# A change to a kernel

A Trainium2 kernel in raw Bass. Each change is traced through the code before it is run; then its result is given, and at the end why.

## The inputs

From the reference program:

~~~python
kernel_name = 'mk_gps_d2_gnn_r32_e562d3'
~~~

The reference program's inputs, by name, type and shape:

~~~text
x: float32 [625, 256]
src: int32 [20000]
dst: int32 [20000]
L0_gnn_W_l: float32 [256, 256]
L0_gnn_W_r: float32 [256, 256]
L0_gnn_att: float32 [4, 64]
L0_gnn_bias: float32 [256]
L0_gnn_gamma: float32 [256]
L0_gnn_beta: float32 [256]
L0_mix_ln1_g: float32 [256]
L0_mix_ln1_b: float32 [256]
L0_mix_Wx: float32 [256, 256]
L0_mix_bx: float32 [256]
L0_mix_Wq: float32 [32, 4]
L0_mix_Wk: float32 [32, 4]
L0_mix_Wv: float32 [32, 32]
L0_mix_Wo: float32 [256, 256]
L0_mix_bo: float32 [256]
L0_mix_ln2_g: float32 [256]
L0_mix_ln2_b: float32 [256]
L0_mix_W1: float32 [256, 1024]
L0_mix_b1: float32 [1024]
L0_mix_W2: float32 [1024, 256]
L0_mix_b2: float32 [256]
L0_ffn_gate_w: float32 [256, 16]
L0_ffn_gate_b: float32 [16]
L0_ffn_w1: float32 [16, 256, 512]
L0_ffn_w2: float32 [16, 256, 512]
L0_ffn_w3: float32 [16, 512, 256]
L1_gnn_Wq: float32 [256, 256]
L1_gnn_bq: float32 [256]
L1_gnn_Wk: float32 [256, 256]
L1_gnn_bk: float32 [256]
L1_gnn_Wv: float32 [256, 256]
L1_gnn_bv: float32 [256]
L1_gnn_Wskip: float32 [256, 256]
L1_gnn_bskip: float32 [256]
L1_gnn_Wgate: float32 [1, 768]
L1_gnn_bgate: float32 [1]
L1_gnn_ln_w: float32 [256]
L1_gnn_ln_b: float32 [256]
L1_gnn_prelu_a: float32 []
L1_mix_kln_weight: float32 [8, 1, 32]
L1_mix_kln_bias: float32 [8, 1, 32]
L1_mix_vln_weight: float32 [8, 1, 32]
L1_mix_vln_bias: float32 [8, 1, 32]
L1_ffn_ln1_w: float32 [256]
L1_ffn_ln2_w: float32 [256]
L1_ffn_wq: float32 [256, 256]
L1_ffn_wk: float32 [128, 256]
L1_ffn_wv: float32 [128, 256]
L1_ffn_wo: float32 [256, 256]
L1_ffn_router_w: float32 [8, 256]
L1_ffn_w1: float32 [8, 682, 256]
L1_ffn_w2: float32 [8, 256, 682]
L1_ffn_w3: float32 [8, 682, 256]
~~~

## The kernel

This version passes the check below. Parts that the changes do not touch are left out, as marked.

~~~python
from contextlib import ExitStack
import numpy as np
import concourse.bass as bass
from concourse import mybir
ALU = mybir.AluOpType
ACT = mybir.ActivationFunctionType
AX = mybir.AxisListType
F32 = mybir.dt.float32
BF16 = mybir.dt.bfloat16
F32R = mybir.dt.float32r
FP16 = mybir.dt.float16
I32 = mybir.dt.int32
U32 = mybir.dt.uint32
N, D, E = 625, 256, 20000
P, T = 125, 5
K2 = D // 128
CHUNKS = [(0, 375, (0, 1, 2)), (375, 250, (3, 4))]
H = 4
HD = D // H
EC = E // P
G = 5
NG = EC // G
NBLK = 8
DH = D // NBLK
KR = 4
FF = 4 * D
NE0, HID0 = 16, 512
NE1, HID1 = 8, 682
BIG = 1e30
OH = N + 1
BANKS = 8
SINGLE = 6
LOWEST = -3e38
VW = 96
LATE = SINGLE + 2
ONEHOTS = (2, 1, 1)
BEHIND = LATE - sum(ONEHOTS)
assert BEHIND % 2 == 0 and len(ONEHOTS) == LATE - 5
EDGE_LINKS = 3
ROUNDS = [(0, 2), (2, 2), (4, 1)]
NODE_TILES = [(0, 1), (2, 3, 4), ()]
assert (NG - LATE) % 4 == 0 and LATE % 4 == 0 and NG - LATE > 8
VECS = [["att", "g_bias", "g_gamma", "g_beta", "ln1_g", "ln1_b", "bo", "ln2_g", "ln2_b", "b2"],
        ["bv", "bskip", "wg_skip", "wg_rst", "wg_diff", "ln_w", "ln_b", "kln_w", "kln_b", "vln_w", "vln_b",
         "rms1", "rms2"]]
V_GATEB = len(VECS[0]) * D
V_SIZE0 = V_GATEB + NE0
V_BGATE = len(VECS[1]) * D
V_PRELU = V_BGATE + 1
V_SIZE = V_PRELU + 1
FB_BX, FB_B1, FB_BQ, FB_BK, FB_SIZE = 0, 2, 10, 12, 14
WCOLS = [[("lr", 512), ("wx", 256), ("wo", 256), ("w1", FF), ("gate0", NE0)],
         [("gq", 256), ("gk", 256), ("gvs", 512), ("aq", 256), ("aqr", 256), ("ak", 256), ("akr", 256), ("av", 128),
          ("ao", 256), ("gate1", NE1)]]
WOFF, W_SIZES = {}, []
# ... lines 56 to 61 left out
SLOTS = 128
# ... lines 63 to 69 left out
def after(eng, sem, value):
    if not (isinstance(value, int) and value <= 0):
        eng.wait_ge(sem, value)
def block_steps(eng, nblk, step):
    for b in range(3):
        step(b, b % 2)
    pairs = (nblk - 3 - 4) // 2
    with eng.Fori(0, pairs) as i:
        step(i * 2 + 3, 1)
        step(i * 2 + 4, 0)
    for b in range(3 + 2 * pairs, nblk):
        step(b, b % 2)
def scores_written(which, g, j, b):
    if isinstance(g, int) and g < SINGLE:
        return 16 * (g * G + j) * (1 - which)
    odd = (b + j) % 2
    before = 16 * SINGLE * G * (1 - which) + 8 * (j - SINGLE * G + odd * (1 - 2 * which))
    return g * (8 * G) + before
class Chain:
    def __init__(self, eng, sem, base=0):
        self.eng, self.sem, self.base, self.n = eng, sem, base, 0
    def note(self, ins):
        self.n += 1
        return ins.then_inc(self.sem, 1)
    def fence(self):
        self.eng.wait_ge(self.sem, self.base + self.n)
    def link(self, ins):
        self.note(ins)
        self.fence()
ARENA = 18436
def build(nc, x_in, src_in, dst_in, dst_cols_in, vec0_in, vec1_in, fb_in, w0_in, w1_in, w2_in, mixw_in, exp0_in, exp0o_in,
          exp1_in, exp1o_in, exp1r_in, rope_in, out):
    ctx = ExitStack()
    with ctx:
        sems = {}
        def sem(name):
            if name not in sems:
                sems[name] = ctx.enter_context(nc.semaphore(name))
            return sems[name]
        def sb(name, shape, dt=F32):
            return ctx.enter_context(nc.sbuf_tensor(name, shape, dt))
        xl_tab = nc.dram_tensor("xl_tab", [N, D], F32).ap()
        xr_tab = nc.dram_tensor("xr_tab", [N, D], F32).ap()
        row_tab = [nc.dram_tensor(f"row_tab{i}", [N, D], F32).ap() for i in range(2)]
        slot_y = nc.dram_tensor("slot_y", [NBLK0 * SLOTS, D], F32).ap()
        pair_scores = [nc.dram_tensor(f"pair_scores{i}", [N * N, H], F32).ap() for i in range(2)]
# ... lines 116 to 149 left out
        before = sb("before", [P, P], BF16)
# ... lines 151 to 168 left out
        with nc.sbuf_tensor("arena", [128, ARENA], F32) as arena:
            pass
        late_pads = [sb("late_pad0", [128, G * D])]
        late_hi = sb("late_hi", [128, T, D], F32R)
# ... lines 173 to 179 left out
        at += 2 * G * OH
        ohT, xr_hi, xr_lo = late_ohT[0:P], late_hi[0:P], late_lo[0:P]
        dst_row = fc[0:P, :, :].rearrange("p k n -> p (k n)").bitcast(I32).rearrange("p (s n) -> p s n", s=2)
        xr_parts = [xr_hi, xr_lo]
        w2 = arena[:, at:at + FF // 128 * D].rearrange("p (k n) -> p k n", n=D)
        at += FF // 128 * D
# ... lines 186 to 217 left out
        banks = [ctx.enter_context(nc.psum_tensor(f"bank{b}", [128, 512], F32)) for b in range(BANKS)]
# ... lines 219 to 224 left out
        def V(layer, name):
            i = VECS[layer].index(name) * D
            return vec[:, i:i + D].unsqueeze(1).to_broadcast([P, T, D])
        def Vt(layer, name, width=D):
            i = VECS[layer].index(name) * D
            return vec[:, i:i + width]
        def W(name, k):
            o, c = WOFF[name]
            return wres[:, k, o:o + c]
        def got(eng, name):
            b, n, _ = ticket[name if isinstance(name, tuple) else (name,)]
            eng.wait_ge(full[b], n)
            return banks[b], free[b]
        def read_out(eng, *key):
            last = {}
            for name, (b, _, n) in ticket.items():
                if name[:len(key)] == key:
                    last[b] = max(last.get(b, 0), n)
            assert last, key
            for b, n in last.items():
                eng.wait_ge(free[b], n)
        def halves(k, off, w):
            return [(slice(q * HD, (q + 1) * HD), fq[q * HD:(q + 1) * HD, k, q, off:off + w]) for q in range(2)]
# ... lines 248 to 250 left out
        def chunks_upto(ns):
            found = []
            for c, (off, w, tiles) in enumerate(CHUNKS):
                tiles = [t for t in tiles if t < ns]
                if tiles:
                    found.append((c, off, len(tiles) * P, tiles))
            return found
        def runs(tiles):
            found = []
            for i, (m, rows) in enumerate(tiles):
                if found and found[-1][3] == rows:
                    found[-1][2] += 1
                else:
                    found.append([i, m, 1, rows])
            return found
        block = ctx.enter_context(nc.Block())
        @block.tensor
        def _(pe):
            def group(name):
                b = ring["at"] % ring["n"]
                ring["at"] += 1
                return bank_for(name, b)
            def bank_for(name, b):
                if uses[b]:
                    pe.wait_ge(free[b], uses[b])
                uses[b] += 1
                fulls[b] += 1
                ticket[name if isinstance(name, tuple) else (name,)] = (b, fulls[b], uses[b])
                return banks[b], full[b]
            def all_free():
                for b in range(BANKS):
                    pe.wait_ge(free[b], uses[b])
            def to_fm(name, src):
                for k in range(K2):
                    for c, (off, w, tiles) in enumerate(CHUNKS):
                        bank, done = group((name, k, c))
                        for t in tiles:
                            mm = pe.transpose(bank[:, t * P - off:t * P - off + P],
                                              src[:, t, k * 128:(k + 1) * 128], ident[0:P, 0:P])
                        mm.then_inc(done, 1)
            def linear_tm(name, f, rhs, width, ks=K2):
                for t in range(T):
                    bank, done = group((name, t))
                    for k in range(ks):
                        mm = pe.matmul(bank[0:P, 0:width], f[:, k, t * P:(t + 1) * P], rhs(k),
                                       start=(k == 0), stop=(k == ks - 1))
                    mm.then_inc(done, 1)
            def linear_fm(name, f, weights, m_tiles, ks=K2):
                for m in range(m_tiles):
                    for c, (off, w, _) in enumerate(CHUNKS):
                        bank, done = group((name, m, c))
                        for k in range(ks):
                            mm = pe.matmul(bank[:, 0:w], W(weights, k)[:, m * 128:(m + 1) * 128],
                                           f[:, k, off:off + w], start=(k == 0), stop=(k == ks - 1))
                        mm.then_inc(done, 1)
# ... lines 306 to 352 left out
                    pe.matmul(bank[:, 0:w], kvbd[:, m * 128:(m + 1) * 128], fd[0:32, 1, off:off + w],
                              start=True, stop=True).then_inc(done, 1)
            read_out(pe, "qkv")
            linear_tm("attn", fb_, lambda k: W("wo", k), D)
            pe.wait_ge(sem("h2"), 1)
            to_fm("h2T", ta)
            read_out(pe, "h2T")
            linear_fm("m1", fb_, "w1", FF // 128)
            read_out(pe, "m1")
            pe.wait_ge(sem("w2_in"), 16)
            linear_tm("m2", mlp, lambda k: w2[:, k, :], D, ks=FF // 128)
            REST = N - 512
            all_free()
            pe.wait_ge(sem("zero16"), 1)
            def zeros(first):
                for m in range(T):
                    pe.matmul(banks[m][0:P, 0:512], zero16[0:1, 0:P], zero16[0:1, 0:512], start=first, stop=not first,
                              skip_group_check=True)
                pe.matmul(banks[5][0:P, 0:4 * REST], zero16[0:1, 0:P], zero16[0:1, 0:4 * REST], start=first,
                          stop=not first, skip_group_check=True)
                return pe.matmul(banks[6][0:P, 0:REST], zero16[0:1, 0:P], zero16[0:1, 0:REST], start=first,
                                 stop=not first, skip_group_check=True)
            zeros(True)
            def count(s, columns):
                for j in columns:
                    for m in range(T):
                        lhsT = oh[:, s, 1, j, m * P:(m + 1) * P]
                        pe.matmul(banks[m][0:P, 0:512], lhsT, oh[:, s, 0, j, 0:512], start=False, stop=False,
                                  skip_group_check=True)
                        rest = banks[5][0:P, m * REST:(m + 1) * REST] if m < 4 else banks[6][0:P, 0:REST]
                        mm = pe.matmul(rest, lhsT, oh[:, s, 0, j, 512:N], start=False, stop=False,
                                       skip_group_check=True)
                return mm
            def count_group(g, s):
                pe.wait_ge(sem("onehot"), g + 1)
                count(s, range(G)).then_inc(sem("onehot_used"), 1)
            with pe.Fori(0, (LATE - BEHIND) // 2) as i:
                for s in range(2):
                    count_group(i * 2 + s, s)
            def late_group(g, b):
                s = b % 2
                pe.wait_ge(sem("onehotT"), g - (LATE - 1))
                for r, (first, n) in enumerate(ROUNDS):
                    after(pe, sem("xr_read"), g * len(ROUNDS) + (r - LATE * len(ROUNDS)))
                    for j in range(n):
                        for part in range(2):
                            for t in range(T):
                                mm = pe.matmul(banks[7][0:P, j * D:(j + 1) * D],
                                               ohT[:, s, t, (first + j) * P:(first + j + 1) * P],
                                               xr_parts[part][:, t, :], start=(part == 0 and t == 0),
                                               stop=(part == 1 and t == T - 1))
                    mm.then_inc(sem("xr_made"), 1)
                    if r == 0:
                        pe.wait_ge(sem("onehot"), g + (1 - BEHIND))
                    mm = count(s, range(first, first + n))
                mm.then_inc(sem("onehot_used"), 1)
            for b in range(4):
                late_group(LATE + b, b)
            with pe.Fori(LATE // 4 + 1, NG // 4) as i:
                for b in range(4):
                    late_group(i * 4 + b, b)
            for g in range(NG - BEHIND, NG):
                count_group(g, g % 2)
            zeros(False).then_inc(sem("counted"), 1)
            pe.wait_ge(sem("counts_out"), 1)
            def attend(name, scores, v_rows, tiles_of):
                ring["n"] = 6
                def turn(i):
                    pe.wait_ge(sem(name + "_prob"), i + 1)
                    for c, off, w, tiles in chunks_upto(tiles_of(steps[i][0])):
                        bank, done = group((name, "pT", i, c))
                        for t in tiles:
                            mm = pe.transpose(bank[0:P, t * P - off:t * P - off + P],
                                              prob[:, i % 3, t * P:(t + 1) * P], ident[0:P, 0:P])
                        mm.then_inc(done, 1)
                def sum_v(i):
                    m, h = steps[i]
                    b = 6 + m % 2
                    if h == 0 and uses[b]:
                        pe.wait_ge(free[b], uses[b])
                    read_out(pe, name, "pT", i)
                    for t in range(tiles_of(m)):
                        mm = pe.matmul(banks[b][0:P, h * 128:h * 128 + VW], probT[:, i % 3, t * P:(t + 1) * P],
                                       v_rows(t, h), start=(t == 0), stop=(t == tiles_of(m) - 1))
                    mm.then_inc(sem(name + "_sum"), 1)
                    if h == H - 1:
                        uses[b] += 1
                        ticket[(name, "agg", m)] = (b, 0, uses[b])
                if scores:
                    scores(0, *steps[0])
                for i in range(len(steps) + 3):
                    if i + 1 < len(steps) and scores:
                        scores(i + 1, *steps[i + 1])
                    if 2 <= i < len(steps) + 2:
                        turn(i - 2)
                    if i >= 3:
                        sum_v(i - 3)
                ring["n"] = BANKS
            attend("l0", None, lambda t, h: xlr[:, t, h * HD:h * HD + VW], all_tiles)
            def experts(name, nblk, units, w_in, w_out, n_out):
                nu = len(units)
                def row_nodes(b, s):
                    pe.wait_ge(sem(name + "_sel"), b + 1)
                    after(pe, sem(name + "_ids"), b)
                    for q in range(2 * T):
                        mm = pe.matmul(banks[7][:, 0:2], sel[:, s, q, :], node_id[:, q % T, :], start=(q == 0),
                                       stop=(q == 2 * T - 1))
                    mm.then_inc(sem(name + "_nodes"), 1)
                def turn_rows(b, s):
                    pe.wait_ge(sem(f"{name}_xs{s}"), (b - s) * 8 + 16)
                    after(pe, sem(name + "_xsT"), b)
                    for k in range(K2):
                        mm = pe.transpose(banks[0][:, k * 128:(k + 1) * 128], xs[:, s, k * 128:(k + 1) * 128],
                                          ident[:, :])
                    mm.then_inc(sem(name + "_turned"), 1)
# ... lines 468 to 480 left out
                def output(b, s):
                    pe.wait_ge(sem(name + f"_wout{s}"), ((b - s) * 8 + 16) * n_out)
                    pe.wait_ge(sem(name + "_mul"), b * nu + nu)
                    after(pe, sem(name + "_ycopied"), b - 1)
                    flat = [x for tiles in units for x in tiles]
                    for m, rows in flat:
                        mm = pe.matmul(banks[5 + s][:, 0:D], hid[0:rows, s, m, :], w_out(s, m), start=(m == 0),
                                       stop=(m == len(flat) - 1))
                    mm.then_inc(sem(name + "_out"), 1)
                def step(b, s):
                    if not (isinstance(b, int) and b + 2 >= nblk):
                        row_nodes(b + 2, s)
                    if not (isinstance(b, int) and b + 1 >= nblk):
                        turn_rows(b + 1, 1 - s)
                    hidden(b, s)
                    if not (isinstance(b, int) and b == 0):
                        output(b - 1, 1 - s)
# ... lines 498 to 503 left out
            def ranks(name, ne):
                pe.wait_ge(sem(name + "_picked"), 1)
                for what, m in (("rank", before), ("total", ones16)):
                    bank, done = group((name, what))
                    pe.matmul(bank[0:P, 0:T * NE0], m[:, :], pick16[:, :, :].rearrange("p t e -> p (t e)"),
                              start=True, stop=True).then_inc(done, 1)
# ... lines 510 to 527 left out
            def l1_scores(i, m, h):
                k = h // 2
                for c, (off, w, _) in enumerate(CHUNKS):
                    bank, done = group(("l1", "s", i, c))
                    pe.matmul(bank[0:P, 0:w], fc[:, k, m * P:(m + 1) * P], fq[:, k, h % 2, off:off + w],
                              start=True, stop=True).then_inc(done, 1)
# ... lines 534 to 557 left out
            def l2_scores(i, m, h):
                g = h // 2
                for c, off, w, _ in chunks_upto(m + 1):
                    bank, done = group(("l2", "s", i, c))
                    pe.matmul(bank[0:P, 0:w], fq[:, g, h % 2, m * P:(m + 1) * P], fc[:, g, off:off + w],
                              start=True, stop=True).then_inc(done, 1)
# ... lines 564 to 577 left out
        def _(dve):
            own = Chain(dve, sem("dve_own"))
            v = nc.vector
            def inverse_root(dst, src, times, plus):
                n = dst.shape[1]
                val, bits, sq = root[:, 0, 0:n], root[:, 1, 0:n], root[:, 2, 0:n]
                own.link(v.tensor_scalar(val, src, times, plus, ALU.mult, ALU.add))
                own.link(v.tensor_scalar(bits.bitcast(I32), val.bitcast(I32), 1, None, ALU.logical_shift_right))
                own.link(v.tensor_scalar(dst.bitcast(I32), bits.bitcast(I32), -1.0, float(0x5F3759DF), ALU.mult,
                                         ALU.add))
                for _ in range(3):
                    own.link(v.tensor_tensor(sq, dst, dst, ALU.mult))
                    own.link(v.scalar_tensor_tensor(sq, sq, -0.5, val, ALU.mult, ALU.mult))
                    own.link(v.scalar_tensor_tensor(dst, sq, 1.5, dst, ALU.add, ALU.mult))
            def layernorm(src, dst, eps, done, stats_of=range(T)):
                for t in stats_of:
                    own.note(v.bn_stats(stats[:, t, :], src[:, t, :]))
                own.fence()
                for t in range(T):
                    own.note(v.bn_aggr(mv[:, t, :], stats[:, t, :]))
                own.fence()
                inverse_root(rstd[:, :], mv[:, :, 1], 1.0, eps)
                for t in range(T):
                    v.tensor_scalar(dst[:, t, :], src[:, t, :], mv[:, t, 0:1], rstd[:, t:t + 1], ALU.subtract,
                                    ALU.mult).then_inc(done[0], 1)
                dve.wait_ge(done[0], done[1])
            def affine(dst, layer, g, b, done):
                own.link(v.tensor_tensor(dst[:, :, :], dst[:, :, :], V(layer, g), ALU.mult))
                v.tensor_tensor(dst[:, :, :], dst[:, :, :], V(layer, b), ALU.add).then_inc(done, 1)
            def rmsnorm(src, dst, weight, junk, done):
                for t in range(T):
                    own.note(v.tensor_tensor_reduce(junk[:, t, :], src[:, t, :], src[:, t, :], 1.0 / D, 0.0, ALU.mult,
                                                    ALU.add, rsum[:, t:t + 1]))
                own.fence()
                inverse_root(rstd[:, :], rsum[:, :], 1.0, 1e-6)
                for t in range(T):
                    ins = v.scalar_tensor_tensor(dst[:, t, :], src[:, t, :], rstd[:, t:t + 1], Vt(1, weight), ALU.mult,
                                                 ALU.mult)
                ins.then_inc(done, 1)
            def from_fm(name, dst):
                for c, (off, w, _) in enumerate(CHUNKS):
                    bank, freed = got(dve, (name, 1, c))
                    v.tensor_copy(dst[:, 1, off:off + w], bank[:, 0:w]).then_inc(freed, 1)
            def copy_indices(g, b):
                for w, a in enumerate((srci, dsti, celli)):
                    ins = v.tensor_copy(idx_ring[:, b % 4, w, :], a[:, bass.ds(g * G, G)])
                ins.then_inc(sem("indices"), 1)
            def score_group(g, b, ch):
                s = b % 2
                dve.wait_ge(sem(f"gathered{s}"), (g - s) * (G * 16) + 2 * G * 16)
                zl, zr = gat[:, s, 0, :], gat[:, s, 1, :]
                ch.link(v.tensor_tensor(zl, zl, zr, ALU.add))
                finish_scores(g, b, ch, zr)
            def finish_scores(g, b, ch, zr):
# ... lines 632 to 640 left out
                v.tensor_reduce(sc_ring[:, s, :, :].rearrange("p g h -> p (g h)"),
                                zl.rearrange("p (a c) -> p a c", c=HD), AX.X, ALU.add).then_inc(sem("scored"), 1)
                if not (static and g + 2 >= NG):
                    copy_indices(g + 2, b + 2)
            def onehots(g, b):
                s = b % 2
                after(dve, sem("onehot_used"), g - 1)
                onehot_columns(g, s, range(G)).then_inc(sem("onehot"), 1)
            def onehot_columns(g, s, columns):
                for j in columns:
                    for w, a in enumerate((srcf, dstf)):
                        ins = v.tensor_scalar(oh[:, s, w, j, :], iota_n[:, :], a[:, bass.ds(g * G + j, 1)], None,
                                              ALU.is_equal)
                return ins
            def onehots_by_node(g, b, tiles):
                s = b % 2
                if 0 in tiles:
                    dve.wait_ge(sem(f"dst_row{s}"), g * 8 + (16 - 8 * (LATE + s)))
                    after(dve, sem("xr_made"), g * len(ROUNDS) - len(ROUNDS) * (LATE + 1))
                for t in tiles:
                    ins = v.tensor_scalar(ohT[:, s, t, :], dst_row[:, s, :], node_f[:, t:t + 1], None, ALU.is_equal)
                if T - 1 in tiles:
                    ins.then_inc(sem("onehotT"), 1)
            def late_group(g, b, ch):
                s = b % 2
                more = not (isinstance(g, int) and g + 1 >= NG)
                dve.wait_ge(sem(f"late{s}"), g * (8 * G) + (16 * G - 8 * G * (LATE + s)))
                for r, (first, n) in enumerate(ROUNDS):
                    dve.wait_ge(sem("xr_made"), g * len(ROUNDS) + (r + 1 - LATE * len(ROUNDS)))
                    zl = gat[:, s, 0, first * D:(first + n) * D]
                    v.tensor_tensor(zl, zl, banks[7][0:P, 0:n * D], ALU.add).then_inc(sem("xr_read"), 1)
                    if r == 0:
                        dve.wait_ge(sem("onehot_used"), g - BEHIND)
                    ins = onehot_columns(g + (1 - BEHIND), 1 - s, range(first, first + n))
                    if r == len(ROUNDS) - 1:
                        ins.then_inc(sem("onehot"), 1)
                    if more:
                        onehots_by_node(g + 1, b + 1, NODE_TILES[r])
                dve.wait_ge(sem("xr_read"), g * len(ROUNDS) + (1 - LATE) * len(ROUNDS))
                finish_scores(g, b, ch, tc[:, :, :].rearrange("p t d -> p (t d)"))
            early = Chain(dve, sem("edge_own"))
            def score_early(*groups):
                for g in groups:
                    score_group(g, g, early)
# ... lines 685 to 712 left out
            for t in range(T):
# ... lines 714 to 716 left out
                v.tensor_copy(td[:, t, :].rearrange("p (h c) -> p h c", h=NBLK), qv[:, :, KR:KR + DH])\
                    .then_inc(freed, 1)
            score_early(0)
            for c, (off, w, _) in enumerate(CHUNKS):
                bank, freed = got(dve, ("kT", c))
                v.tensor_copy(fd[0:32, 0, off:off + w], bank[0:32, 0:w]).then_inc(freed, 1)
            read_out(dve, "kT")
            own.link(v.tensor_reduce(kstat[:, 0:1], fd[0:32, 0, :], AX.X, ALU.max))
            v.tensor_scalar(kstat[:, 1:2], kstat[:, 0:1], -1.0, None, ALU.mult).then_inc(sem("kmax"), 1)
            own.fence()
            q4 = te[:, :, 0:32].rearrange("p t (h r) -> p t h r", h=NBLK)
            qst = hstat[:, 0, :].rearrange("p (t h) -> p t h", t=T)
            qsu = hstat[:, 1, :].rearrange("p (t h) -> p t h", t=T)
            def spread(a):
                return a.unsqueeze(3).to_broadcast([P, T, NBLK, KR])
            own.link(v.tensor_reduce(qst, q4, AX.X, ALU.max))
            v.tensor_tensor(q4, q4, spread(qst), ALU.subtract).then_inc(sem("qshift"), 1)
            dve.wait_ge(sem("kexp"), 1)
            own.link(v.reciprocal(kstat[:, 0:1], kstat[:, 2:3]))
            v.tensor_scalar(fd[0:32, 0, :], fd[0:32, 0, :], kstat[:, 0:1], None, ALU.mult).then_inc(sem("ksoft"), 1)
            dve.wait_ge(sem("qexp"), 1)
            own.link(v.tensor_reduce(qst, q4, AX.X, ALU.add))
            own.link(v.reciprocal(qsu, qst))
            v.tensor_tensor(q4, q4, spread(qsu), ALU.mult).then_inc(sem("qsoft"), 1)
            score_early(1)
            bank, freed = got(dve, "kN")
            v.tensor_copy(te[:, :, 32:64], bank[0:P, 0:160].rearrange("p (t r) -> p t r", t=T))\
                .then_inc(freed, 1)
            for c, (off, w, _) in enumerate(CHUNKS):
                bank, freed = got(dve, ("qT", c))
                v.tensor_copy(fd[0:32, 1, off:off + w], bank[0:32, 0:w]).then_inc(freed, 1)
            bank, freed = got(dve, "kv")
            dve.wait_ge(sem("blocks"), 1)
            v.tensor_tensor(kvbd[:, :], bank[0:32, 0:D], block4[:, :], ALU.mult)\
                .then_inc(freed, 1)
            for c, (off, w, _) in enumerate(CHUNKS):
                bank, freed = got(dve, ("qkv", 1, c))
                v.tensor_copy(fb_[:, 1, off:off + w], bank[:, 0:w]).then_inc(freed, 1)
            for t in range(T):
                bank, freed = got(dve, ("attn", t))
                v.tensor_tensor(tb[:, t, :], bank[0:P, 0:D], tb[:, t, :], ALU.add).then_inc(freed, 1)
            read_out(dve, "attn")
            score_early(2)
            layernorm(tb, ta, 1e-5, (sem("ln"), 2 * T))
            affine(ta, 0, "ln2_g", "ln2_b", sem("h2"))
            own.link(v.tensor_tensor(tb[:, :, :], tb[:, :, :], V(0, "b2"), ALU.add))
            from_fm("h2T", fb_)
            score_early(3, 4)
            for t in range(T):
                bank, freed = got(dve, ("m2", t))
                v.tensor_tensor(tb[:, t, :], bank[0:P, 0:D], tb[:, t, :], ALU.add).then_inc(freed, 1)
            read_out(dve, "m2")
            dve.wait_ge(sem("iotas"), 5)
            own.link(v.tensor_tensor(x[:, :, :], x[:, :, :], tb[:, :, :], ALU.add))
            o = 0
            for g, n in zip(range(5, LATE), ONEHOTS):
                for _ in range(n):
                    onehots(o, o % 2)
                    o += 1
                score_early(g)
            xr = xlr[:, :, D:2 * D]
            own.link(v.tensor_copy(xr_hi, xr))
            own.link(v.tensor_tensor(xr_lo, xr, xr_hi.bitcast(F32), ALU.subtract))
            onehots(LATE - BEHIND, 0)
            onehots_by_node(LATE, 0, range(T))
            late0 = LATE * EDGE_LINKS
            per = EDGE_LINKS - 1
            ch = Chain(dve, sem("edge_own"), late0)
            for b in range(4):
                late_group(LATE + b, b, ch)
            with dve.Fori(LATE // 4 + 1, NG // 4 - 1) as i:
                ch = Chain(dve, sem("edge_own"), i * (4 * per) + (late0 - LATE * per))
                for b in range(4):
                    late_group(i * 4 + b, b, ch)
            ch = Chain(dve, sem("edge_own"), late0 + (NG - 4 - LATE) * per)
            for b in range(4):
                late_group(NG - 4 + b, b, ch)
            for g in range(NG - BEHIND + 1, NG):
                onehots(g, g % 2)
            def merge_scores(m):
                dve.wait_ge(sem(f"sdense{m % 2}"), 32 * (m // 2 + 1))
                both = sdense[:, m % 2, :, :, :].rearrange("p w n h -> p w (n h)")
                own.link(v.tensor_tensor(both[:, 0, :], both[:, 0, :], both[:, 1, :], ALU.max))
            merge_scores(0)
            REST = N - 512
            dve.wait_ge(sem("counted"), 1)
            for w in range(2):
                dve.wait_ge(sem(f"blank{w}"), T * 16)
            for m in range(T):
                own.note(v.tensor_copy(cnt[:, m, 0:512], banks[m][0:P, :]))
            own.note(v.tensor_copy(cnt[:, 0:4, 512:N], banks[5][0:P, 0:4 * REST].rearrange("p (m n) -> p m n", m=4)))
            v.tensor_copy(cnt[:, 4, 512:N], banks[6][0:P, 0:REST]).then_inc(sem("counts_out"), 1)
            own.fence()
            dve.wait_ge(sem("counts_out"), 1)
            own.link(v.tensor_scalar(nmask[:, :, :], cnt[:, :, :], 0.0, -BIG, ALU.is_equal, ALU.mult))
            def attend(name, take_scores, tiles_of, weigh, guard, dst, beside=None):
                def maxima(i):
                    m, h = steps[i]
                    if not weigh and i >= 3:
                        dve.wait_ge(sem(name + "_prob"), i - 2)
                    take_scores(i, m, h)
                    v.tensor_scalar(rneg[:, i:i + 1], rmx[:, i:i + 1], -1.0, None, ALU.mult)\
                        .then_inc(sem(name + "_max"), 1)
                def weights(i):
                    if not weigh:
                        return
                    m, h = steps[i]
                    dve.wait_ge(sem(name + "_exp"), i + 1)
                    if i >= 3:
                        read_out(dve, name, "pT", i - 3)
                    v.tensor_tensor_reduce(prob[:, i % 3, :], expd[:, i % 3, :], cnt[:, m, :], 1.0, 0.0, ALU.mult,
                                           ALU.add, rden[:, i:i + 1]).then_inc(sem(name + "_prob"), 1)
                def normalize(m):
                    cols = slice(m * H, (m + 1) * H)
                    dve.wait_ge(sem(name + "_prob"), (m + 1) * H)
                    own.link(guard(rrec[:, cols], rden[:, cols]))
                    own.link(v.reciprocal(rrec[:, cols], rrec[:, cols]))
                    dve.wait_ge(sem(name + "_sum"), (m + 1) * H)
                    b = 6 + m % 2
                    v.tensor_tensor(dst[:, m, :].rearrange("p (h c) -> p h c", h=H),
                                    banks[b][0:P, :].rearrange("p (h c) -> p h c", h=H)[:, :, 0:HD],
# ... lines 838 to 853 left out
            def l0_take(i, m, h):
                if h == 0 and m > 0:
                    merge_scores(m)
                v.tensor_tensor_reduce(masked[:, i % 3, :], sdense[:, m % 2, 0, :, h], nmask[:, m, :], 1.0, LOWEST,
                                       ALU.add, ALU.max, rmx[:, i:i + 1]).then_inc(sem("l0_taken"), 1)
                dve.wait_ge(sem("l0_taken"), i + 1)
            def from_banks(name, mask, scale, tiles_of):
                def take(i, m, h):
                    parts = chunks_upto(tiles_of(m))
                    for c, off, w, _ in parts:
                        bank, freed = got(dve, (name, "s", i, c))
                        v.tensor_tensor_reduce(
                            masked[:, i % 3, off:off + w], bank[0:P, 0:w], mask(m, off, w), scale, -3e38,
                            ALU.add, ALU.max, (rmx if c == 0 else rmx_a)[:, i:i + 1]).then_inc(freed, 1)
                    read_out(dve, name, "s", i)
                    if len(parts) == 2:
                        own.link(v.tensor_tensor(rmx[:, i:i + 1], rmx[:, i:i + 1], rmx_a[:, i:i + 1], ALU.max))
                return take
# ... lines 872 to 882 left out
            def route(name, gate_name, ne, nblk, bias, eps):
# ... lines 884 to 892 left out
                own.link(v.tensor_reduce(rmax[:, :], lg[:, :, 0:ne], AX.X, ALU.max))
                v.tensor_tensor(lg[:, :, 0:ne], lg[:, :, 0:ne], wide(rmax), ALU.subtract)\
                    .then_inc(sem(gate_name + "_sh"), 1)
                dve.wait_ge(sem(gate_name + "_exp"), 1)
# ... lines 897 to 949 left out
            def experts(name, nblk, units, then):
                nu = len(units)
                def select(b, s):
                    after(dve, sem(name + "_nodes"), b - 1)
                    after(dve, sem(name + "_shift"), b)
                    v.tensor_tensor(sel[:, s, :, :], iota_s[:, :].unsqueeze(1).to_broadcast([P, 2 * T, SLOTS]),
                                    slot_rel[:, :].unsqueeze(2).to_broadcast([P, 2 * T, SLOTS]), ALU.is_equal)\
                        .then_inc(sem(name + "_sel"), 1)
                    dve.wait_ge(sem(name + "_sel"), b + 1)
                    v.tensor_scalar(slot_rel[:, :], slot_rel[:, :], float(SLOTS), None, ALU.subtract)\
                        .then_inc(sem(name + "_shift"), 1)
                def node_ids(b, s):
                    dve.wait_ge(sem(name + "_nodes"), b + 1)
                    after(dve, sem(name + "_turned"), b - 1)
                    v.tensor_copy(ids[:, s, :], banks[7][:, 0:1]).then_inc(sem(name + "_ids"), 1)
# ... lines 965 to 981 left out
                def copy_y(b, s):
                    dve.wait_ge(sem(name + "_out"), b + 1)
                    if not (isinstance(b, int) and b < 2):
                        dve.wait_ge(sem(f"{name}_stored{s}"), (b - s) * 8)
                    v.tensor_copy(ys[:, s, :], banks[5 + s][:, 0:D]).then_inc(sem(name + "_ycopied"), 1)
# ... lines 987 to 1023 left out
            def gate_parts(t):
                skip = xlr[:, t, D:2 * D]
                own.link(v.tensor_tensor(ta[:, t, :], skip, te[:, t, :], ALU.subtract))
                for j, (a, w) in enumerate(((skip, "wg_skip"), (te[:, t, :], "wg_rst"), (ta[:, t, :], "wg_diff"))):
                    own.note(v.tensor_tensor_reduce(tb[:, t, :], a, Vt(1, w), 1.0, 0.0, ALU.mult, ALU.add,
                                                    gpart[:, j, t:t + 1]))
                    own.fence()
            def beside_l1(i):
                if i == 0:
                    own.link(v.tensor_reduce(hstat[:, 0, :], heads(xn), AX.X, ALU.add))
                elif i == 1:
                    own.link(v.tensor_scalar(hstat[:, 0, :], hstat[:, 0, :], 1.0 / DH, None, ALU.mult))
                    own.link(v.tensor_tensor(heads(td), heads(xn), hb(0), ALU.subtract))
                elif i == 2:
                    own.link(v.tensor_tensor(tc[:, :, :], td[:, :, :], td[:, :, :], ALU.mult))
# ... lines 1039 to 1124 left out
            def from_fm(name, dst):
                for c, (off, w, _) in enumerate(CHUNKS):
                    bank, freed = got(act, (name, 0, c))
                    a.activation(dst[:, 0, off:off + w], bank[:, 0:w], ACT.Copy).then_inc(freed, 1)
            def biased(name, f, bias, func=ACT.Identity, tiles=(0,)):
                for m in tiles:
                    for c, (off, w, _) in enumerate(CHUNKS):
                        bank, freed = got(act, (name, m, c))
                        a.activation(f[:, m, off:off + w], bank[:, 0:w], func, bias=fbias[:, bias + m:bias + m + 1])\
                            .then_inc(freed, 1)
# ... lines 1135 to 1162 left out
                def turned_out(i):
                    if i >= 3:
                        act.wait_ge(sem(name + "_sum"), i - 2)
                    for c, off, w, _ in chunks_upto(tiles_of(steps[i][0])):
                        bank, freed = got(act, (name, "pT", i, c))
                        a.activation(probT[:, i % 3, off:off + w], bank[0:P, 0:w], ACT.Copy).then_inc(freed, 1)
# ... lines 1169 to 1173 left out
            def shares(name, ne):
                act.wait_ge(sem(name + "_sh"), 1)
                a.activation(pr[:, :, 0:ne], lg[:, :, 0:ne], ACT.Exp).then_inc(sem(name + "_exp"), 1)
            def experts(name, nblk, units):
                nu = len(units)
                def copy_turned(b, s):
                    act.wait_ge(sem(name + "_turned"), b + 1)
                    after(act, sem(name + "_hid"), (b - 1) * nu)
                    a.activation(xsT[:, s, :, :], banks[0][:, 0:2 * SLOTS].rearrange("p (k n) -> p k n", k=K2),
                                 ACT.Copy).then_inc(sem(name + "_xsT"), 1)
                def store(b, s):
                    act.wait_ge(sem(name + "_ycopied"), b + 1)
                    act.dma_start(slot_y[bass.ds(b * SLOTS, SLOTS), :], ys[:, s, :])\
                        .then_inc(sem(f"{name}_stored{s}"), 16)
# ... lines 1188 to 1230 left out
        def _(pool):
# ... lines 1232 to 1271 left out
            def gather(g, b, j):
                late = not isinstance(g, int) or g >= LATE
                for w, tab in enumerate((xl_tab,) if late else (xl_tab, xr_tab)):
                    p.indirect_dma_start(
                        out=gat[:, b % 2, w, j * D:(j + 1) * D], out_offset=None, in_=tab,
                        in_offset=bass.IndirectOffsetOnAxis(ap=idx_ring[:, b % 4, w, j:j + 1], axis=0))\
                        .then_inc(sem(f"late{b % 2}" if late else f"gathered{b % 2}"), 16)
            def scatter(g, b, j):
                static = isinstance(g, int)
                which = 0 if static and g < SINGLE else (b + j) % 2
                after(pool, sem(f"scattered{which}"), scores_written(which, g, j, b))
                pool.sem_inc(sem("pool_turn"), 1)
                p.indirect_dma_start(
                    out=pair_scores[which], in_=sc_ring[:, b % 2, j, :], in_offset=None,
                    out_offset=bass.IndirectOffsetOnAxis(ap=idx_ring[:, b % 4, 2, j:j + 1], axis=0))\
                    .then_inc(sem(f"scattered{which}"), 16)
            def turn(g, b):
                pool.wait_ge(sem("indices"), g + 1)
                pool.wait_ge(sem("scored"), g - 1)
                pool.sem_inc(sem("pool_turn"), 1)
                for j in range(G):
                    gather(g, b, j)
                    scatter(g - 2, b - 2, j)
# ... lines 1295 to 1308 left out
            for g in (NG - 2, NG - 1):
                pool.wait_ge(sem("scored"), g + 1)
                for j in range(G):
                    scatter(g, g, j)
            for w in range(2):
                pool.wait_ge(sem(f"scattered{w}"), scores_written(w, NG, 0, NG))
            def choices(name, tab, nblk):
                def gather_rows(b, s):
                    pool.wait_ge(sem(name + "_ids"), b + 1)
                    after(pool, sem(name + "_turned"), b - 1)
                    pool.sem_inc(sem("pool_turn"), 1)
                    p.indirect_dma_start(out=xs[:, s, :], out_offset=None, in_=tab,
                                         in_offset=bass.IndirectOffsetOnAxis(ap=ids[:, s, :], axis=0))\
                        .then_inc(sem(f"{name}_xs{s}"), 16)
                pool.wait_ge(sem(name + "_tab"), 16)
                block_steps(pool, nblk, gather_rows)
                for s in range(2):
                    pool.wait_ge(sem(f"{name}_stored{s}"), 16 * ((nblk + 1 - s) // 2))
                for t in range(T):
                    for j in range(2):
                        p.indirect_dma_start(out=yg[:, j, t, :], out_offset=None, in_=slot_y,
                                             in_offset=bass.IndirectOffsetOnAxis(ap=sloti[:, j, t:t + 1], axis=0))\
                            .then_inc(sem(f"back{t}"), 16)
            choices("e0", row_tab[0], NBLK0)
            pool.wait_ge(sem("e0_added"), 2 * T)
            for q in range(2):
                p.memset(fq[(1 - q) * HD:(2 - q) * HD, :, q, :], 0.0).then_inc(sem("fq_zeros"), 1)
            choices("e1", row_tab[1], NBLK1)
        @block.sync
        def _(sp):
            sp.dma_start(x[:, :, :], x_in.rearrange("(t p) d -> p t d", p=P)).then_inc(sem("x_in"), 16)
            n_lr = WOFF["lr"][1]
            sp.dma_start(wres[:, :, 0:n_lr], w0_in[:, :, 0:n_lr]).then_inc(sem("wlr_in"), 16)
            sp.dma_start(srci[:, :], src_in).then_inc(sem("edges_in"), 16)
            sp.dma_start(dsti[:, :], dst_in).then_inc(sem("edges_in"), 16)
            sp.dma_start(vec[:, 0:V_SIZE0], vec0_in.partition_broadcast(P)).then_inc(sem("vec0_in"), 16)
            sp.dma_start(fbias[:, :], fb_in).then_inc(sem("fb_in"), 16)
            sp.dma_start(wres[:, :, n_lr:W_SIZES[0]], w0_in[:, :, n_lr:]).then_inc(sem("w0_in"), 16)
            sp.wait_ge(sem("mixw0"), 1)
            for q in range(4):
                rows = slice(32 * q, 32 * q + 32)
                sp.dma_start(mixw[rows, q, :], mixw_in[:, 0:KR + DH]).then_inc(sem("mixw_in"), 16)
                for k in range(K2):
                    at = (4 * k + q) * KR
                    sp.dma_start(mixk[rows, k, at:at + KR], mixw_in[:, KR + DH:]).then_inc(sem("mixw_in"), 16)
            cells = [t.rearrange("(m p n) h -> m p (n h)", m=T, p=P) for t in pair_scores]
            def blank_cells(w, tiles):
                for m in tiles:
                    sp.dma_start(cells[w][m], cnt[:, 0:4, :].rearrange("p m n -> p (m n)"))\
                        .then_inc(sem(f"blank{w}"), 16)
            sp.wait_ge(sem("blank"), 1)
            blank_cells(0, range(3))
            read_out(sp, "lr")
            for w, tab in enumerate((xl_tab, xr_tab)):
                sp.dma_start(tab.rearrange("(t p) d -> p t d", p=P), xlr[:, :, w * D:(w + 1) * D])\
                    .then_inc(sem("tables"), 16)
            blank_cells(0, range(3, T))
            sp.dma_start(w2, w2_in).then_inc(sem("w2_in"), 16)
            sp.wait_ge(sem("h2"), 1)
            blank_cells(1, range(T))
            rows = dst_cols_in.rearrange("(g c) p -> g (c p)", c=G)
            def dst_rows(g, s):
                after(sp, sem("onehotT"), g - (LATE + 1))
                sp.dma_start(dst_row[:, s, :], rows[bass.ds(g, 1), :].rearrange("a n -> (a n)").partition_broadcast(P))\
                    .then_inc(sem(f"dst_row{s}"), 16)
            dst_rows(LATE, 0)
            dst_rows(LATE + 1, 1)
            with sp.Fori(LATE // 2 + 1, NG // 2) as i:
                for s in range(2):
                    dst_rows(i * 2 + s, s)
            for w in range(2):
                sp.wait_ge(sem(f"scattered{w}"), scores_written(w, NG, 0, NG))
            for m in range(T):
                if m == 1:
                    sp.wait_ge(sem("counts_out"), 1)
                if m >= 2:
                    sp.wait_ge(sem("l0_taken"), (m - 1) * H)
                for w in range(2):
                    sp.dma_start(sdense[:, m % 2, w, :, :].rearrange("p n h -> p (n h)"), cells[w][m])\
                        .then_inc(sem(f"sdense{m % 2}"), 16)
            def expert_weights(name, nblk, nu, w_in, w_outs):
                def owned(b, *weights):
                    owner = sp.value_load(bown_i[0:1, bass.ds(b, 1)], min_val=0, max_val=w_in.shape[0] - 1)
                    return [w[bass.ds(owner, 1)].rearrange("e p n -> (e p) n") for w in weights]
                def load_out(b, s):
                    parts = owned(b, *w_outs)
                    after(sp, sem(name + "_out"), b - 1)
                    for part, slot in zip(parts, (exo, exo_r)):
                        sp.dma_start(slot[0:part.shape[0], s, 0:part.shape[1]], part)\
                            .then_inc(sem(f"{name}_wout{s}"), 16)
                def load(b, s):
                    w, = owned(b, w_in)
                    after(sp, sem(name + "_hid"), (b - 1) * nu)
                    sp.dma_start(exw[:, s, 0:w.shape[1]], w).then_inc(sem(f"{name}_in{s}"), 16)
                    if not (isinstance(b, int) and b == 0):
                        load_out(b - 1, 1 - s)
                sp.wait_ge(sem(name + "_owners"), 1)
                block_steps(sp, nblk, load)
                load_out(nblk - 1, (nblk - 1) % 2)
            def store_rows(name, tab, src):
                sp.dma_start(tab.rearrange("(t p) d -> p t d", p=P), src[:, :, :]).then_inc(sem(name + "_tab"), 16)
            sp.wait_ge(sem("xn1"), T)
            store_rows("e0", row_tab[0], xn)
            expert_weights("e0", NBLK0, 1, exp0_in, [exp0o_in])
            sp.wait_ge(sem("e0_slots"), 1)
            sp.dma_start(wres[:, :, 0:W_SIZES[1]], w1_in).then_inc(sem("w1_in"), 16)
            sp.dma_start(vec[:, 0:V_SIZE], vec1_in.partition_broadcast(P)).then_inc(sem("vec1_in"), 16)
            sp.wait_ge(sem("e0_added"), 2 * T)
            sp.dma_start(rope, rope_in).then_inc(sem("rope_in"), 16)
            read_out(sp, "l2", "agg")
            sp.wait_ge(sem("flat"), 1)
            store_rows("e1", row_tab[1], ta)
            expert_weights("e1", NBLK1, 2, exp1_in, [exp1o_in, exp1r_in])
            for t in range(T):
                sp.wait_ge(sem("e1_added"), 2 * t + 2)
                sp.dma_start(out[t * P:(t + 1) * P, :], x[:, t, :]).then_inc(sem("out"), 16)
            sp.wait_ge(sem("out"), T * 16)
def kernel(**inputs):
    import concourse.bacc as bacc
    from concourse.bass_utils import run_bass_kernel_spmd
    a = {k: np.asarray(v) for k, v in inputs.items()}
    def halves(*ws):
        w = np.concatenate(ws, axis=-1)
        return w.reshape(K2, 128, w.shape[-1]).transpose(1, 0, 2)
    def columns(v):
        return v.reshape(-1, 128).T
# ... lines 1435 to 1448 left out
    rope = np.stack([np.tile(np.cos(emb).T, (2, 1)), np.tile((np.sin(emb) * sign).T, (2, 1))], axis=1)
    def expert(win, wgate, wout, rows):
        n_exp, _, hidden = win.shape
        w_in = np.concatenate([w.reshape(n_exp, K2, 128, hidden).transpose(0, 2, 1, 3).reshape(n_exp, 128, -1)
                               for w in (win, wgate)], axis=2)
        main = hidden // rows * rows
        w_out = wout[:, :main].reshape(n_exp, -1, rows, D).transpose(0, 2, 1, 3).reshape(n_exp, rows, -1)
        return w_in, w_out, wout[:, main:]
# ... lines 1457 to 1482 left out
    for name, v in arrays.items():
        v = np.ascontiguousarray(v)
        in_map[f"in_{name}"] = v
        args.append(nc.dram_tensor(f"in_{name}", v.shape, mybir.dt.from_np(v.dtype), kind="ExternalInput").ap())
    args.append(nc.dram_tensor("out_x", (N, D), F32, kind="ExternalOutput").ap())
# ... lines 1488 to 1490 left out
~~~

## The check

Each version is built for the chip and then run in the instruction-level simulator with its race detector on. The run must end, and the outputs must be finite and agree with the reference within bounds. A version can fail by a data race, a semaphore race, a deadlock, NaN or inf, wrong values, a read of memory that it has not written, or a refusal by the build. The simulator fills memory that was never written with NaN and refuses most reads of bytes that still belong to an earlier tile.

## Change 1, to the kernel above

~~~diff
--- before.py
+++ after.py
@@ -773,12 +773,14 @@
                 for _ in range(n):
                     onehots(o, o % 2)
                     o += 1
-                score_early(g)
+                if g < LATE - 1:
+                    score_early(g)
             xr = xlr[:, :, D:2 * D]
+            onehots_by_node(LATE, 0, range(T))
             own.link(v.tensor_copy(xr_hi, xr))
+            onehots(o, o % 2)
+            score_early(LATE - 1)
             own.link(v.tensor_tensor(xr_lo, xr, xr_hi.bitcast(F32), ALU.subtract))
-            onehots(LATE - BEHIND, 0)
-            onehots_by_node(LATE, 0, range(T))
             late0 = LATE * EDGE_LINKS
             per = EDGE_LINKS - 1
             ch = Chain(dve, sem("edge_own"), late0)
@@ -1364,13 +1366,15 @@
                     .then_inc(sem("tables"), 16)
             blank_cells(0, range(3, T))
             sp.dma_start(w2, w2_in).then_inc(sem("w2_in"), 16)
-            sp.wait_ge(sem("h2"), 1)
-            blank_cells(1, range(T))
             rows = dst_cols_in.rearrange("(g c) p -> g (c p)", c=G)
             def dst_rows(g, s):
                 after(sp, sem("onehotT"), g - (LATE + 1))
                 sp.dma_start(dst_row[:, s, :], rows[bass.ds(g, 1), :].rearrange("a n -> (a n)").partition_broadcast(P))\
                     .then_inc(sem(f"dst_row{s}"), 16)
+            for m in range(T):
+                sp.wait_ge(sem("scored"), m + 1)
+                blank_cells(1, [m])
+            sp.wait_ge(sem("h2"), 1)
             dst_rows(LATE, 0)
             dst_rows(LATE + 1, 1)
             with sp.Fori(LATE // 2 + 1, NG // 2) as i:
~~~

### Trace

1. The diff, hunk by hunk.
- DVE: the tail loop keeps `onehots` for g = 5, 6, 7 but scores only 5 and 6.
- DVE: `onehots_by_node(LATE, 0, range(T))` moves ahead of the `xr_hi` copy. It touches `ohT` slot 0, `dst_row` slot 0 and semaphore `onehotT`.
- DVE: `onehots(o, o % 2)` and `score_early(LATE - 1)` sit between the `xr_hi` copy and the `xr_lo` subtract.
- SP: `blank_cells(1, ...)` becomes five DMAs, each behind `scored >= m + 1`. The `h2` wait now follows them, just before `dst_rows(LATE, 0)`.

2. Is `onehots(o, o % 2)` the same group as before? LATE = 8, sum(ONEHOTS) = 4, BEHIND = 4. The loop emits o = 0, 1 at g = 5, then 2 at g = 6 and 3 at g = 7, leaving o = 4. LATE - BEHIND = 4, slot 0, so group and slot match. Its wait is `onehot_used >= 3`. PE meets this in its Fori over i = 0, 1, which counts groups 0 to 3 with `onehot >= 1..4`. This closes.

3. Can the SP waits lock? `scored` reaches 5 after groups 0 to 4, and `score_early(3, 4)` comes before the m2 reads. `w2_in` is issued before these waits, so PE's m2 does not depend on them. DVE then waits `dst_row0 >= 8*8 + 16 - 64 = 16`, which SP issues after `scored >= 5` and `h2 >= 1`. Both come from DVE work already done. `dst_rows(9, 1)` needs `onehotT >= 0`, skipped. The pool lines that wait on `blank1` are left out. On the printed lines no cycle appears: scatters use table 0 for g < 6, and blank 1 needs only groups 0 to 4 scored.

4. Are chain counts kept? `early` notes go in order 0 to 7, still before `ch` starts at base `LATE * EDGE_LINKS` = 24. `own` merely interleaves with `early` on a different semaphore. `copy_indices(g + 2)` for g = 7 is later in DVE order but has the same count. This closes.

5. Do the moved writes collide with the gather buffers of group 7? Group 7 reads `gat[:, 1, 0/1, :]`. The addresses of `late_hi`, `late_lo` and `late_ohT` follow a pad of G*D, and the arena layout is partly left out. `xr_lo` is still written after `score_early(7)`. Whether `late_hi` or `late_ohT` overlaps slot 1 cannot be settled from printed lines.

6. What did `onehotT` announce to PE? In the old order DVE ran `own.link(... xr_hi ...)`, `own.link(... xr_lo ...)`, then `onehots(4)`, then `onehots_by_node(8)`, whose last tile does `ins.then_inc(sem("onehotT"), 1)`. Each link fences on `dve_own`, so `onehotT >= 1` implied that both parts were complete. In the new order DVE increments `onehotT` to 1 first, and only afterwards issues the `xr_hi` copy and, after scoring group 7, the `xr_lo` subtract.

7. Does another PE wait cover those writes? `late_group(8, 0)` begins with `pe.wait_ge(sem("onehotT"), g - (LATE - 1))`, value 1. Round r = 0 has `after(pe, sem("xr_read"), 24 + (0 - 24))`, value 0, skipped. Then for j = 0, 1 the matmuls read `xr_parts[0][:, t, :]`, then `xr_parts[1][:, t, :]`. The wait `pe.wait_ge(sem("onehot"), g + (1 - BEHIND))`, value 5, comes only after all r = 0 matmuls. The earlier waits, up to `onehot >= 4`, are met by increments before `onehotT`. `all_free`, `zero16` and the m2 bank waits are also older. Nothing PE has waited on follows either copy.

8. Could engine timing serve as the order? The Trainium skill's architecture page says engines run in parallel and synchronize only through semaphores. PE may begin its first matmul on `xr_hi` while DVE is writing it. For `xr_lo` the gap is wider: DVE still has ten one-hot columns and a full `score_group(7)` to run, including a `gathered1` wait of 6*80 + 160 = 640, before it writes. PE needs none of that to reach part 1. If `xr_lo` shares bytes with a gathered half, that half's accesses are unordered with the read as well.

9. Later trips: round r = 1 needs `xr_read >= 1`, which DVE gives in its `late_group(8)`, after `xr_lo`. So only round 0 of group 8 is exposed, with two columns of scores built from wrong `xr` values. Group 9 waits `onehotT >= 2`, issued inside DVE's late group, so it is ordered.

10. Weighing: the unordered read of `xr_hi` and `xr_lo` by PE in round 0 of group 8 exists on every schedule. Wrong or stale values would be a consequence, met after the race detector sees the pair. The pool wait on `blank1` and the arena overlap stay unsettled but are secondary. The forecast is a data race in SBUF between DVE's `xr_hi`/`xr_lo` writes and PE's first late matmuls.

Verdict before the run: it fails with a data race (chance of passing: 3 in 100).

### Result

The version failed with a data race.

~~~text
RaceCondition: Single-core race (core 0)
READ(late_hi) without proper synchronization with prior op WRITE(late_hi) which is DVE instruction #247, but this READ is only synchronized with DVE instructions through #246.
Prior Instruction I-4145 : DVE TensorCopy out=[dt.float32r@late_hi_set:[[1280, 125], [1, 1280]]] in=[dt.float32@xlr_set+256:[[2560, 125], [512, 5], [1, 256]]]  update:S[dve_own]++1
Current Instruction I-448 :  PE Matmult wait:S[onehotT]>=1 out=[dt.float32@bank7_set:[[512, 125], [1, 256]]] in=[dt.float32r@late_hi_set:[[1280, 125], [1, 256]], dt.float32r@late_ohT_set:[[6250, 125], [1, 125]]] start_tensor_calc=True stop_tensor_calc=False tile_size=(128, 128) tile_position=(0, 0) 
~~~

## Trying a fix

Steps 6 to 8 found this: DVE #247, I-4145, is the `xr_hi` copy into `late_hi`; PE I-448 waits `onehotT` >= 1, covering DVE only through #246. For PE's `onehotT` wait to cover both parts, the first `onehotT` increment must follow them; holding back tile `T - 1` alone keeps the other tiles early.

~~~diff
--- before.py
+++ after.py
@@ -777,9 +777,10 @@
                     score_early(g)
             xr = xlr[:, :, D:2 * D]
-            onehots_by_node(LATE, 0, range(T))
+            onehots_by_node(LATE, 0, range(T - 1))
             own.link(v.tensor_copy(xr_hi, xr))
             onehots(o, o % 2)
             score_early(LATE - 1)
             own.link(v.tensor_tensor(xr_lo, xr, xr_hi.bitcast(F32), ALU.subtract))
+            onehots_by_node(LATE, 0, [T - 1])
             late0 = LATE * EDGE_LINKS
             per = EDGE_LINKS - 1
~~~

Tile 4 now carries the single `onehotT` increment after the fenced `xr_lo` subtract, so PE's wait covers both parts and all five tiles. The counts stay, and SP still refills `dst_row` slot 0 only after tile 4 has read it. PE's groups 0 to 3 need no `onehotT`, so `onehots(4)` can proceed. The left-out arena layout and the pool's wait on `blank1` remain a small risk; a pass is likely. Chance of passing: 88 in 100.

The patched version passed the check.

The run confirms that one `onehotT` increment after the fenced `xr_lo` subtract satisfies the check; the patched version was not run on a chip. The patch cures the fault. It gives up the early place of tile 4 alone; tiles 0 to 3, the deferred group 7 scoring and the SP reorder stay. The forecast's doubts about the arena and `blank1` rested on left-out lines. No hunk was tested alone.

## Why change 1 failed

The deciding rule is that engines meet only through semaphores, as the Trainium skill's architecture page states; an increment covers only the writes that precede it.

In the passing kernel both fenced `own.link` writes preceded the `onehotT` increment, so it covered them without naming them.

A chip could be harmed by the change as well, since PE may read `xr_hi` during its write and `xr_lo` long before it (not run).

The trace in hindsight. The forecast was right, by the reported cause. Steps 6 and 7 decided it.

One count is false. Step 8 says "ten one-hot columns"; `onehot_columns(g, s, range(G))` makes five columns, in ten `tensor_scalar` instructions. The 640 there recounts correctly.

Steps 3 and 5 rested partly on left-out lines, the pool's wait on `blank1` and the arena layout. The patched version keeps the SP reorder, the early place of tiles 0 to 3 and the `xr_hi` copy before `score_early(LATE - 1)`, and the check raised nothing about them. That settles those doubts for the patched version under the check, not for a chip. The unordered `xr_lo` read named in step 10 is closed too, because the increment now follows that subtract.

To carry over. When a producer's increment is moved ahead of other writes on its engine, list every buffer that the code behind the wait reads or writes, and check whether that semaphore was silently covering accesses that now follow the increment and that no other wait covers.
